# A change to a kernel

A Trainium2 kernel in Tile for eight cores. Each change is traced through the code before it is run; then its result is given, and at the end why.

## The inputs

From the reference program:

~~~python
kernel_name = 'mk_adaln_ffn_d1_seqx_r4_23ee62'
~~~

The reference program's inputs, by name, type and shape, before any split over the cores:

~~~text
x: bfloat16 [2, 1024, 256]
cond_256: bfloat16 [2, 64]
L0_cond_q_right: bfloat16 [4, 64]
L0_cond_spectral_gate: bfloat16 [1, 1, 1, 64]
L0_ffn_Wr: bfloat16 [8, 256]
L0_ffn_W1: bfloat16 [8, 256, 1024]
L0_ffn_b1: bfloat16 [8, 1024]
L0_ffn_W2: bfloat16 [8, 1024, 256]
L0_ffn_b2: bfloat16 [8, 256]
~~~

## The kernel

This version passes the check below.

~~~python
import numpy as np
import concourse.bass as bass
import concourse.tile as tile
from concourse import mybir
from concourse.libnrt import (
    PhysicalAddress,
    get_dma_mask_from_physical,
    logical_to_physical_core_id,
)
BF = mybir.dt.bfloat16
F32 = mybir.dt.float32
ALU = mybir.AluOpType
ACTF = mybir.ActivationFunctionType
AX = mybir.AxisListType
ET = mybir.EngineType
GROUPS = [list(range(8))]
EPS = 1e-8
E7 = 7
def input_shard_spec():
    return {"x": ("core_a", ("core_b", "hbm"), None)}
def _sign_table():
    s = np.array([[0, -1, -1, -1], [1, 0, -1, 1], [1, 1, 0, -1], [1, -1, 1, 0]], float)
    r = np.zeros((4, 4, 4))
    which = [[0, 1, 2, 3], [1, 0, 3, 2], [2, 3, 0, 1], [3, 2, 1, 0]]
    sign = [[1, -1, -1, -1], [1, 1, 1, -1], [1, -1, 1, 1], [1, 1, -1, 1]]
    conj = [1, -1, -1, -1]
    for i in range(4):
        for j in range(4):
            n = which[i][j]
            r[i, j, n] = sign[i][j] * conj[n]
    both = np.stack([r, np.einsum("im,mjn->ijn", s, r)])
    tab = np.zeros((2, 2, 2, 4, 4))
    for jj in range(2):
        for k in range(2):
            tab[jj, :, k] = both[:, :, 2 * k + jj, :]
    return tab
def _constants():
    import ml_dtypes
    c = np.zeros((128, 128 + 64), np.float32)
    c[:, :128] = np.eye(128)
    c[:, 128:192] = np.concatenate([np.eye(64), np.eye(64)])
    tab = _sign_table().reshape(2, 2, 2, 2, 2, 4)
    tab = tab.transpose(1, 5, 0, 3, 2, 4).reshape(8, 16)
    words = np.zeros((128, 16), np.float32)
    words[:8] = tab
    both = np.concatenate([c.astype(ml_dtypes.bfloat16).view(np.uint16), words.view(np.uint16)], axis=1)
    return both.view(ml_dtypes.bfloat16)
def kernel(tc, ins, outs):
    nc = tc.nc
    x, cond, qr, gate = ins["x"], ins["cond_256"], ins["L0_cond_q_right"], ins["L0_cond_spectral_gate"]
    wr, w1, b1, w2, b2 = (ins["L0_ffn_" + n] for n in ("Wr", "W1", "b1", "W2", "b2"))
    consts = nc.inline_tensor(_constants(), name="consts")
    out_v = outs[0][:, :, :].flatten().rearrange("(r p i f) -> p r i f", r=8, p=128, i=2)
    engines = {ET.PE, ET.Activation, ET.DVE, ET.Pool, ET.SP}
    with (
        tc.sbuf_pool(name="sb", bufs=1) as sb,
        tc.psum_pool(name="ps", bufs=1) as ps,
        tc.manual_schedule(engines=engines),
    ):
        hb = [[ps.tile([128, 4, 128], F32, name=f"h{i}{g}") for g in range(2)] for i in range(2)]
        y = ps.tile([128, 2, 256], F32, name="y")
        xps = ps.tile([128, 2, 256], F32, name="xps")
        rps = ps.tile([128, 2, 256], F32, name="rps")
        mi = ps.tile([128, 64], F32, name="mi")
        mps, nps, tps, lps = mi[:, 0:8], mi[:, 8:11], mi[:, 16:40], mi[:, 40:56]
        nc.scalar.preload_act_table(ACTF.Gelu)
        r8 = sb.tile([8, 64], BF, name="r8")
        nc.sync.dma_start(r8[:], qr[None, :, :].broadcast_to([2, 4, 64]))
        a8 = sb.tile([8, 64], BF, name="a8")
        nc.scalar.dma_start(a8[:], cond[:, None, :].broadcast_to([2, 4, 64]))
        ct = sb.tile([128, 224], BF, name="ct")
        nc.gpsimd.dma_start(ct[:], consts[:, :])
        xt = sb.tile([128, 2, 256], BF, name="xt")
        nc.sync.dma_start(xt[:], x[:, :, :].flatten().rearrange("(p i d) -> p i d", p=128, i=2))
        w1t = sb.tile([128, 2, 1024], BF, name="w1t")
        w1v = w1[E7, :, :].rearrange("(k p) f -> p k f", k=2)
        nc.scalar.dma_start(w1t[:, :, 0:512], w1v[:, :, 0:512])
        nc.sync.dma_start(w1t[:, :, 512:1024], w1v[:, :, 512:1024])
        w2t = sb.tile([128, 8, 256], BF, name="w2t")
        w2v = w2[E7, :, :].rearrange("(k p) d -> p k d", k=8)
        nc.scalar.dma_start(w2t[:, 0:4], w2v[:, 0:4])
        nc.sync.dma_start(w2t[:, 4:8], w2v[:, 4:8])
        grow = sb.tile([1, 2, 64], BF, name="grow")
        nc.gpsimd.dma_start(grow[:], gate[0, 0, :, None, :].broadcast_to([1, 2, 64]))
        wz = sb.tile([128, 256], BF, name="wz")
        nc.vector.memset(wz[:], 0.0)
        b1r = sb.tile([128, 128], BF, name="b1r")
        nc.vector.memset(b1r[:], 0.0)
        nc.gpsimd.dma_start(b1r[0:8, :], b1[E7, :].rearrange("(k p) -> k p", k=8))
        wrr = sb.tile([8, 256], BF, name="wrr")
        nc.gpsimd.dma_start(wrr[:], wr[:, :])
        b2r = sb.tile([1, 256], BF, name="b2r")
        nc.gpsimd.dma_start(b2r[:], b2[E7 : E7 + 1, :])
        mhalf = sb.tile([128, 1], F32, name="mhalf")
        nc.gpsimd.memset(mhalf[:], -0.5)
        p4 = sb.tile([8, 4, 64], F32, name="p4")
        nc.vector.memset(p4[:], 0.0)
        ones = sb.tile([1, 128], BF, name="ones")
        nc.vector.memset(ones[:], 1.0)
        nw = sb.tile([8, 2], F32, name="nw")
        nc.vector.memset(nw[:, 0:1], 0.25)
        nc.vector.memset(nw[:, 1:2], 0.5)
        ident = ct[:, 0:128]
        mask = ct[:, 128:192]
        tab = ct[:].bitcast(F32)[0:8, 96:112]
        def warm(n):
            for _ in range(n):
                nc.tensor.matmul(rps[:, 0, :], wz[:, 0:128], wz[:], start=True, stop=True)
        warm(WARM[0])
        sqa = sb.tile([8, 2, 64], F32, name="sqa")
        sqr = sb.tile([8, 2, 64], F32, name="sqr")
        nc.scalar.square(sqr[:], r8[:, None, :].broadcast_to([8, 2, 64]))
        nc.scalar.square(sqa[:], a8[:, None, :].broadcast_to([8, 2, 64]))
        nc.vector.tensor_tensor(
            p4[:, 0:4:3, :], a8[:, None, :].broadcast_to([8, 2, 64]), r8[:, None, :].broadcast_to([8, 2, 64]), ALU.mult
        )
        flat = "p a b -> p (a b)"
        for jj in range(2):
            nc.tensor.matmul(
                mps, p4[:, 2 * jj : 2 * jj + 2, :].rearrange(flat), tab[:, 8 * jj : 8 * jj + 8], start=(jj == 0), stop=(jj == 1)
            )
        nc.tensor.matmul(nps[:, 0:1], sqa[:].rearrange(flat), nw[:, 0:1], start=True, stop=True)
        nc.tensor.matmul(nps[:, 1:2], sqr[:].rearrange(flat), nw[:, 1:2], start=True, stop=True)
        nc.tensor.matmul(nps[:, 2:3], grow[:].rearrange(flat), ones[:, 0:1], start=True, stop=True)
        for k in range(2):
            for i in range(2):
                nc.tensor.matmul(
                    xps[:, k, 128 * i : 128 * i + 128],
                    xt[:, i, 128 * k : 128 * k + 128],
                    ident,
                    start=True,
                    stop=True,
                )
        xT = sb.tile([128, 2, 256], BF, name="xT")
        nc.scalar.copy(xT[:, 0], xps[:, 0])
        rot = sb.tile([128, 2, 2, 2, 64], BF, name="rot")
        n2 = sb.tile([128, 1], F32, name="n2")
        n3 = sb.tile([128, 1], F32, name="n3")
        rs = sb.tile([128, 1], F32, name="rs")
        s = sb.tile([128, 1], F32, name="s")
        def make_rot(o):
            nc.vector.tensor_tensor(
                rot[:, o].rearrange("p k i c -> p (k i) c"),
                mask[:, None, :].broadcast_to([128, 4, 64]),
                mps[:, 4 * o : 4 * o + 4, None].broadcast_to([128, 4, 64]),
                ALU.mult,
            )
        make_rot(0)
        nc.vector.tensor_scalar(n2[:], nps[:, 0:1], EPS, None, ALU.add)
        nc.vector.scalar_tensor_tensor(n3[:], nps[:, 1:2], EPS, n2[:], ALU.add, ALU.mult)
        nc.gpsimd.tensor_tensor(rs[:], n3[:], mhalf[:], ALU.pow)
        make_rot(1)
        nc.vector.tensor_copy(xT[:, 1], xps[:, 1])
        nc.vector.tensor_scalar(s[:], nps[:, 2:3], rs[:], None, ALU.mult)
        for i in range(2):
            for g in range(2):
                nc.tensor.matmul(
                    hb[i][g][:], b1r[:], ident[:, 4 * g : 4 * g + 4, None].broadcast_to([128, 4, 128]), start=True, stop=False
                )
        xr = sb.tile([128, 2, 256], BF, name="xr")
        wrT = sb.tile([128, 2, 8], BF, name="wrT")
        def rotate(o):
            for k in range(2):
                nc.tensor.matmul(
                    rps[:, o, :],
                    rot[:, o, k].rearrange(flat),
                    xT[:, k, :],
                    start=(k == 0),
                    stop=(k == 1),
                )
        rotate(0)
        nc.scalar.mul(xr[:, 0], rps[:, 0], s[:])
        rotate(1)
        for k in range(2):
            nc.tensor.matmul(tps[:, 8 * k : 8 * k + 8], wrr[:, 128 * k : 128 * k + 128], ident[0:8, 0:8], start=True, stop=True)
        nc.tensor.matmul(y[:], ones[:], b2r[:, None, :].broadcast_to([1, 2, 256]), start=True, stop=False)
        nc.vector.tensor_scalar(wrT[:], tps[:, 0:16].rearrange("p (k e) -> p k e", k=2), 0.5, None, ALU.mult)
        nc.vector.tensor_scalar(xr[:, 1], rps[:, 1], s[:], None, ALU.mult)
        hT = sb.tile([128, 2, 8, 128], BF, name="hT")
        def first(i, g, k, f):
            nc.tensor.matmul(
                hb[i][g][:, f, :],
                w1t[:, k, 512 * g + 128 * f : 512 * g + 128 * f + 128],
                xr[:, k, 128 * i : 128 * i + 128],
                start=False,
                stop=(k == 1 and f == 3),
            )
        def act(i, g):
            nc.scalar.activation(hT[:, i, 4 * g : 4 * g + 4, :], hb[i][g][:], ACTF.Gelu)
        def second(i, g):
            for f in range(4 * g, 4 * g + 4):
                nc.tensor.matmul(y[:, i, :], hT[:, i, f, :], w2t[:, f, :], start=False, stop=(i == 1 and f == 7))
        for g in range(2):
            for f in range(4):
                first(0, g, 0, f)
        for i in range(2):
            for k in range(2):
                nc.tensor.matmul(
                    lps[:, 8 * i : 8 * i + 8], xr[:, k, 128 * i : 128 * i + 128], wrT[:, k, :], start=(k == 0), stop=(k == 1)
                )
        for g in range(2):
            for f in range(4):
                first(0, g, 1, f)
        act(0, 0)
        mx = sb.tile([128, 2], F32, name="mx")
        l3 = lps.rearrange("p (i e) -> p i e", i=2)
        nc.vector.tensor_reduce(mx[:], l3, AX.X, ALU.max)
        u = sb.tile([128, 2, 8], F32, name="u")
        for i in range(2):
            nc.scalar.activation(u[:, i], l3[:, i], ACTF.Tanh, scale=-1.0, bias=mx[:, i : i + 1])
        act(0, 1)
        v = sb.tile([128, 2, 8], F32, name="v")
        nc.vector.tensor_scalar(v[:], u[:], 1.0, None, ALU.add)
        nc.vector.reciprocal(v[:], v[:])
        nc.vector.tensor_scalar(v[:], v[:], 2.0, -1.0, ALU.mult, ALU.add)
        se = sb.tile([128, 2], F32, name="se")
        nc.vector.tensor_reduce(se[:], v[:], AX.X, ALU.add)
        nc.vector.reciprocal(se[:], se[:])
        p7 = sb.tile([128, 2], F32, name="p7")
        nc.vector.tensor_tensor(p7[:], v[:, :, E7], se[:], ALU.mult)
        for k in range(2):
            for f in range(4):
                first(1, 0, k, f)
        second(0, 0)
        act(1, 0)
        second(0, 1)
        for k in range(2):
            for f in range(4):
                first(1, 1, k, f)
        act(1, 1)
        second(1, 0)
        second(1, 1)
        yo = [sb.tile([128, 256], BF, name=f"yo{i}") for i in range(2)]
        for i in range(2):
            nc.vector.scalar_tensor_tensor(yo[i][:], y[:, i, :], p7[:, i : i + 1], xt[:, i, :], ALU.mult, ALU.add)
        near = [sb.tile([128, 3, 256], BF, name=f"near{i}") for i in range(2)]
        far = [sb.tile([128, 4, 256], BF, name=f"far{i}") for i in range(2)]
        with tc.collective(replica_groups=GROUPS, shared_outs=[t[:] for t in near + far], sems=4) as cc:
            masks = _masks()
            count = [bin(m).count("1") for m in masks]
            for arm in tc.SwitchCoreId([ET.Pool], n=256):
                rank = arm.logical % 8
                if rank == 0:
                    cc.wait_entry_barrier(synchronizes=[])
                    for i in range(2):
                        cc.wait_inc(cc.sems[2 * i], sum(count[1:4]), acquire=[near[i][:]])
                        cc.wait_inc(cc.sems[2 * i + 1], sum(count[4:8]), acquire=[far[i][:]])
                else:
                    dst = PhysicalAddress.from_phys(
                        logical_to_physical_core_id(arm.logical - rank, arm.node_id_4, trn_type="TRN2"),
                        node_id=arm.node_id_4,
                    )
                    for i in range(2):
                        cc.remote_dma(
                            near[i][:, rank - 1, :] if rank < 4 else far[i][:, rank - 4, :],
                            yo[i][:],
                            remote_sem=cc.sems[2 * i + (rank >= 4)],
                            pid=dst.pnc,
                            routing_id=dst.rid,
                            dma_engine_mask=masks[rank],
                        )
        for arm in tc.SwitchCoreId([ET.SP], n=256):
            if arm.logical % 8 == 0:
                for i in range(2):
                    nc.sync.dma_start(out_v[:, 0, i, :], yo[i][:])
                    nc.sync.dma_start(out_v[:, 1:4, i, :], near[i][:])
                    nc.sync.dma_start(out_v[:, 4:8, i, :], far[i][:])
WARM = [10]
def _masks():
    masks = []
    for r in range(8):
        m = 0xFFFF
        for node in range(4):
            for lg in range(0, 128, 8):
                ps = logical_to_physical_core_id(lg + r, node, trn_type="TRN2")
                pd = logical_to_physical_core_id(lg, node, trn_type="TRN2")
                m &= get_dma_mask_from_physical(ps, pd)
        masks.append(m)
    return masks
~~~

## The check

Each version is built for the chip and then run in the instruction-level simulator with its race detector on. The run must end, and the outputs must be finite and agree with the reference within bounds. A version can fail by a data race, a semaphore race, a deadlock, NaN or inf, wrong values, a read of memory that it has not written, or a refusal by the build. The simulator fills memory that was never written with NaN and refuses most reads of bytes that still belong to an earlier tile. Tile gives a tile its slot at its first write; tiles of one tag take their slots in the order in which the code first writes them, while other ready work may be reordered; a deadlock over slots is found when the kernel is built.

## Change 1, to the kernel above

~~~diff
--- before.py
+++ after.py
@@ -36,15 +36,8 @@
     return tab
 def _constants():
     import ml_dtypes
-    c = np.zeros((128, 128 + 64), np.float32)
-    c[:, :128] = np.eye(128)
-    c[:, 128:192] = np.concatenate([np.eye(64), np.eye(64)])
     tab = _sign_table().reshape(2, 2, 2, 2, 2, 4)
-    tab = tab.transpose(1, 5, 0, 3, 2, 4).reshape(8, 16)
-    words = np.zeros((128, 16), np.float32)
-    words[:8] = tab
-    both = np.concatenate([c.astype(ml_dtypes.bfloat16).view(np.uint16), words.view(np.uint16)], axis=1)
-    return both.view(ml_dtypes.bfloat16)
+    return tab.transpose(1, 5, 0, 3, 2, 4).reshape(8, 16).astype(ml_dtypes.bfloat16)
 def kernel(tc, ins, outs):
     nc = tc.nc
     x, cond, qr, gate = ins["x"], ins["cond_256"], ins["L0_cond_q_right"], ins["L0_cond_spectral_gate"]
@@ -52,41 +45,45 @@
     consts = nc.inline_tensor(_constants(), name="consts")
     out_v = outs[0][:, :, :].flatten().rearrange("(r p i f) -> p r i f", r=8, p=128, i=2)
     engines = {ET.PE, ET.Activation, ET.DVE, ET.Pool, ET.SP}
+    flat = "p a b -> p (a b)"
     with (
         tc.sbuf_pool(name="sb", bufs=1) as sb,
         tc.psum_pool(name="ps", bufs=1) as ps,
         tc.manual_schedule(engines=engines),
     ):
         hb = [[ps.tile([128, 4, 128], F32, name=f"h{i}{g}") for g in range(2)] for i in range(2)]
-        y = ps.tile([128, 2, 256], F32, name="y")
-        xps = ps.tile([128, 2, 256], F32, name="xps")
+        y = [ps.tile([128, 256], F32, name=f"y{i}") for i in range(2)]
         rps = ps.tile([128, 2, 256], F32, name="rps")
         mi = ps.tile([128, 64], F32, name="mi")
-        mps, nps, tps, lps = mi[:, 0:8], mi[:, 8:11], mi[:, 16:40], mi[:, 40:56]
+        xps = hb[1][1][:].rearrange("p (k i) t -> p k (i t)", k=2)
+        mps, cps, gps, tps, lps = mi[:, 0:8], mi[:, 8:14], mi[:, 14:15], mi[:, 16:32], mi[:, 32:48]
+        wz = sb.tile([128, 256], BF, name="wz")
+        nc.vector.memset(wz[:], 0.0)
+        ident = sb.tile([128, 128], BF, name="ident")
+        nc.vector.memset(ident[:], 1.0)
+        nc.gpsimd.affine_select(ident[:], ident[:], [[-1, 128]], ALU.is_equal, 0.0, base=0, channel_multiplier=1)
         nc.scalar.preload_act_table(ACTF.Gelu)
-        r8 = sb.tile([8, 64], BF, name="r8")
-        nc.sync.dma_start(r8[:], qr[None, :, :].broadcast_to([2, 4, 64]))
-        a8 = sb.tile([8, 64], BF, name="a8")
-        nc.scalar.dma_start(a8[:], cond[:, None, :].broadcast_to([2, 4, 64]))
-        ct = sb.tile([128, 224], BF, name="ct")
-        nc.gpsimd.dma_start(ct[:], consts[:, :])
         xt = sb.tile([128, 2, 256], BF, name="xt")
         nc.sync.dma_start(xt[:], x[:, :, :].flatten().rearrange("(p i d) -> p i d", p=128, i=2))
+        r8 = sb.tile([8, 64], BF, name="r8")
+        nc.scalar.dma_start(r8[:], qr[None, :, :].broadcast_to([2, 4, 64]))
+        a8 = sb.tile([8, 64], BF, name="a8")
+        nc.sync.dma_start(a8[:], cond[:, None, :].broadcast_to([2, 4, 64]))
+        b1r = sb.tile([128, 128], BF, name="b1r")
+        nc.vector.memset(b1r[:], 0.0)
+        nc.scalar.dma_start(b1r[0:8, :], b1[E7, :].rearrange("(k p) -> k p", k=8))
+        tab = sb.tile([8, 16], BF, name="tab")
+        nc.gpsimd.dma_start(tab[:], consts[:, :])
         w1t = sb.tile([128, 2, 1024], BF, name="w1t")
         w1v = w1[E7, :, :].rearrange("(k p) f -> p k f", k=2)
-        nc.scalar.dma_start(w1t[:, :, 0:512], w1v[:, :, 0:512])
-        nc.sync.dma_start(w1t[:, :, 512:1024], w1v[:, :, 512:1024])
+        nc.sync.dma_start(w1t[:, :, 0:512], w1v[:, :, 0:512])
+        nc.scalar.dma_start(w1t[:, :, 512:1024], w1v[:, :, 512:1024])
+        grow = sb.tile([1, 64], BF, name="grow")
+        nc.gpsimd.dma_start(grow[:], gate[0, 0, :, :])
         w2t = sb.tile([128, 8, 256], BF, name="w2t")
         w2v = w2[E7, :, :].rearrange("(k p) d -> p k d", k=8)
-        nc.scalar.dma_start(w2t[:, 0:4], w2v[:, 0:4])
-        nc.sync.dma_start(w2t[:, 4:8], w2v[:, 4:8])
-        grow = sb.tile([1, 2, 64], BF, name="grow")
-        nc.gpsimd.dma_start(grow[:], gate[0, 0, :, None, :].broadcast_to([1, 2, 64]))
-        wz = sb.tile([128, 256], BF, name="wz")
-        nc.vector.memset(wz[:], 0.0)
-        b1r = sb.tile([128, 128], BF, name="b1r")
-        nc.vector.memset(b1r[:], 0.0)
-        nc.gpsimd.dma_start(b1r[0:8, :], b1[E7, :].rearrange("(k p) -> k p", k=8))
+        nc.sync.dma_start(w2t[:, 0:4], w2v[:, 0:4])
+        nc.scalar.dma_start(w2t[:, 4:8], w2v[:, 4:8])
         wrr = sb.tile([8, 256], BF, name="wrr")
         nc.gpsimd.dma_start(wrr[:], wr[:, :])
         b2r = sb.tile([1, 256], BF, name="b2r")
@@ -95,112 +92,116 @@
         nc.gpsimd.memset(mhalf[:], -0.5)
         p4 = sb.tile([8, 4, 64], F32, name="p4")
         nc.vector.memset(p4[:], 0.0)
+        q4 = sb.tile([8, 4, 64], BF, name="q4")
+        nc.vector.memset(q4[:], 0.0)
         ones = sb.tile([1, 128], BF, name="ones")
         nc.vector.memset(ones[:], 1.0)
-        nw = sb.tile([8, 2], F32, name="nw")
-        nc.vector.memset(nw[:, 0:1], 0.25)
-        nc.vector.memset(nw[:, 1:2], 0.5)
-        ident = ct[:, 0:128]
-        mask = ct[:, 128:192]
-        tab = ct[:].bitcast(F32)[0:8, 96:112]
+        mask = sb.tile([128, 64], BF, name="mask")
+        nc.vector.tensor_tensor(mask[:], ident[:, 0:64], ident[:, 64:128], ALU.add)
         def warm(n):
             for _ in range(n):
                 nc.tensor.matmul(rps[:, 0, :], wz[:, 0:128], wz[:], start=True, stop=True)
-        warm(WARM[0])
-        sqa = sb.tile([8, 2, 64], F32, name="sqa")
-        sqr = sb.tile([8, 2, 64], F32, name="sqr")
-        nc.scalar.square(sqr[:], r8[:, None, :].broadcast_to([8, 2, 64]))
-        nc.scalar.square(sqa[:], a8[:, None, :].broadcast_to([8, 2, 64]))
+        def transpose_x(i, k):
+            nc.tensor.matmul(
+                xps[:, k, 128 * i : 128 * i + 128], xt[:, i, 128 * k : 128 * k + 128], ident[:], start=True, stop=True
+            )
+        def bias(i, g, part):
+            nc.tensor.matmul(
+                hb[i][g][:, 2 * part : 2 * part + 2, :],
+                b1r[:],
+                ident[:, 4 * g + 2 * part : 4 * g + 2 * part + 2, None].broadcast_to([128, 2, 128]),
+                start=(part == 0),
+                stop=False,
+            )
+        warm(9)
+        transpose_x(0, 0)
+        transpose_x(1, 0)
+        nc.tensor.matmul(cps[:, 2:6], r8[:, None, :].broadcast_to([8, 2, 64]), ident[0:8, 0:4], start=True, stop=True)
+        nc.tensor.matmul(cps[:, 0:2], a8[:, None, :].broadcast_to([8, 2, 64]), ident[0:8, 0:8:4], start=True, stop=True)
+        transpose_x(0, 1)
+        transpose_x(1, 1)
+        warm(1)
+        bias(0, 0, 0)
         nc.vector.tensor_tensor(
             p4[:, 0:4:3, :], a8[:, None, :].broadcast_to([8, 2, 64]), r8[:, None, :].broadcast_to([8, 2, 64]), ALU.mult
         )
-        flat = "p a b -> p (a b)"
-        for jj in range(2):
-            nc.tensor.matmul(
-                mps, p4[:, 2 * jj : 2 * jj + 2, :].rearrange(flat), tab[:, 8 * jj : 8 * jj + 8], start=(jj == 0), stop=(jj == 1)
-            )
-        nc.tensor.matmul(nps[:, 0:1], sqa[:].rearrange(flat), nw[:, 0:1], start=True, stop=True)
-        nc.tensor.matmul(nps[:, 1:2], sqr[:].rearrange(flat), nw[:, 1:2], start=True, stop=True)
-        nc.tensor.matmul(nps[:, 2:3], grow[:].rearrange(flat), ones[:, 0:1], start=True, stop=True)
-        for k in range(2):
-            for i in range(2):
+        hi = p4[:].bitcast(BF).rearrange("p a (c two) -> p a c two", two=2)[:, :, :, 1]
+        nc.vector.tensor_tensor(q4[:, 0:4:3, :], p4[:, 0:4:3, :], hi[:, 0:4:3, :], ALU.subtract)
+        step = 0
+        for part in (hi, q4[:]):
+            for jj in range(2):
                 nc.tensor.matmul(
-                    xps[:, k, 128 * i : 128 * i + 128],
-                    xt[:, i, 128 * k : 128 * k + 128],
-                    ident,
-                    start=True,
-                    stop=True,
+                    mps, part[:, 2 * jj : 2 * jj + 2, :], tab[:, 8 * jj : 8 * jj + 8], start=(step == 0), stop=(step == 3)
                 )
+                step += 1
+        nc.tensor.matmul(gps, grow[:, None, :].broadcast_to([1, 2, 64]), ones[:, 0:1], start=True, stop=True)
+        bias(0, 0, 1)
+        bias(0, 1, 0)
+        sq = sb.tile([128, 6], F32, name="sq")
+        nrm = sb.tile([128, 2], F32, name="nrm")
         xT = sb.tile([128, 2, 256], BF, name="xT")
+        nc.scalar.activation(sq[:, 0:2], cps[:, 0:2], ACTF.Square, accum_out=nrm[:, 0:1])
+        nc.scalar.activation(sq[:, 2:6], cps[:, 2:6], ACTF.Square, accum_out=nrm[:, 1:2])
         nc.scalar.copy(xT[:, 0], xps[:, 0])
-        rot = sb.tile([128, 2, 2, 2, 64], BF, name="rot")
         n2 = sb.tile([128, 1], F32, name="n2")
         n3 = sb.tile([128, 1], F32, name="n3")
         rs = sb.tile([128, 1], F32, name="rs")
         s = sb.tile([128, 1], F32, name="s")
-        def make_rot(o):
+        nc.vector.tensor_copy(xT[:, 1], xps[:, 1])
+        nc.vector.tensor_scalar(n2[:], nrm[:, 0:1], EPS, None, ALU.add)
+        nc.vector.scalar_tensor_tensor(n3[:], nrm[:, 1:2], EPS, n2[:], ALU.add, ALU.mult)
+        nc.gpsimd.tensor_tensor(rs[:], n3[:], mhalf[:], ALU.pow)
+        rot = sb.tile([128, 2, 2, 2, 64], BF, name="rot")
+        for o in range(2):
             nc.vector.tensor_tensor(
                 rot[:, o].rearrange("p k i c -> p (k i) c"),
                 mask[:, None, :].broadcast_to([128, 4, 64]),
                 mps[:, 4 * o : 4 * o + 4, None].broadcast_to([128, 4, 64]),
                 ALU.mult,
             )
-        make_rot(0)
-        nc.vector.tensor_scalar(n2[:], nps[:, 0:1], EPS, None, ALU.add)
-        nc.vector.scalar_tensor_tensor(n3[:], nps[:, 1:2], EPS, n2[:], ALU.add, ALU.mult)
-        nc.gpsimd.tensor_tensor(rs[:], n3[:], mhalf[:], ALU.pow)
-        make_rot(1)
-        nc.vector.tensor_copy(xT[:, 1], xps[:, 1])
-        nc.vector.tensor_scalar(s[:], nps[:, 2:3], rs[:], None, ALU.mult)
-        for i in range(2):
-            for g in range(2):
-                nc.tensor.matmul(
-                    hb[i][g][:], b1r[:], ident[:, 4 * g : 4 * g + 4, None].broadcast_to([128, 4, 128]), start=True, stop=False
-                )
+        nc.vector.tensor_scalar(s[:], gps, rs[:], None, ALU.mult)
         xr = sb.tile([128, 2, 256], BF, name="xr")
         wrT = sb.tile([128, 2, 8], BF, name="wrT")
-        def rotate(o):
+        def rotate(o, i):
+            cols = slice(128 * i, 128 * i + 128)
             for k in range(2):
                 nc.tensor.matmul(
-                    rps[:, o, :],
-                    rot[:, o, k].rearrange(flat),
-                    xT[:, k, :],
-                    start=(k == 0),
-                    stop=(k == 1),
+                    rps[:, o, cols], rot[:, o, k].rearrange(flat), xT[:, k, cols], start=(k == 0), stop=(k == 1)
                 )
-        rotate(0)
-        nc.scalar.mul(xr[:, 0], rps[:, 0], s[:])
-        rotate(1)
+        for o in range(2):
+            for i in range(2):
+                rotate(o, i)
+        for i in range(2):
+            cols = slice(128 * i, 128 * i + 128)
+            nc.scalar.mul(xr[:, 0, cols], rps[:, 0, cols], s[:])
+            nc.vector.tensor_scalar(xr[:, 1, cols], rps[:, 1, cols], s[:], None, ALU.mult)
+        bias(0, 1, 1)
         for k in range(2):
             nc.tensor.matmul(tps[:, 8 * k : 8 * k + 8], wrr[:, 128 * k : 128 * k + 128], ident[0:8, 0:8], start=True, stop=True)
-        nc.tensor.matmul(y[:], ones[:], b2r[:, None, :].broadcast_to([1, 2, 256]), start=True, stop=False)
-        nc.vector.tensor_scalar(wrT[:], tps[:, 0:16].rearrange("p (k e) -> p k e", k=2), 0.5, None, ALU.mult)
-        nc.vector.tensor_scalar(xr[:, 1], rps[:, 1], s[:], None, ALU.mult)
+        nc.vector.tensor_scalar(wrT[:], tps.rearrange("p (k e) -> p k e", k=2), 0.5, None, ALU.mult)
         hT = sb.tile([128, 2, 8, 128], BF, name="hT")
-        def first(i, g, k, f):
-            nc.tensor.matmul(
-                hb[i][g][:, f, :],
-                w1t[:, k, 512 * g + 128 * f : 512 * g + 128 * f + 128],
-                xr[:, k, 128 * i : 128 * i + 128],
-                start=False,
-                stop=(k == 1 and f == 3),
-            )
+        def first(i, g):
+            for k in range(2):
+                for f in range(4):
+                    nc.tensor.matmul(
+                        hb[i][g][:, f, :],
+                        w1t[:, k, 512 * g + 128 * f : 512 * g + 128 * f + 128],
+                        xr[:, k, 128 * i : 128 * i + 128],
+                        start=False,
+                        stop=(k == 1 and f == 3),
+                    )
         def act(i, g):
             nc.scalar.activation(hT[:, i, 4 * g : 4 * g + 4, :], hb[i][g][:], ACTF.Gelu)
         def second(i, g):
             for f in range(4 * g, 4 * g + 4):
-                nc.tensor.matmul(y[:, i, :], hT[:, i, f, :], w2t[:, f, :], start=False, stop=(i == 1 and f == 7))
-        for g in range(2):
-            for f in range(4):
-                first(0, g, 0, f)
+                nc.tensor.matmul(y[i][:], hT[:, i, f, :], w2t[:, f, :], start=False, stop=(f == 7))
+        first(0, 0)
         for i in range(2):
             for k in range(2):
                 nc.tensor.matmul(
                     lps[:, 8 * i : 8 * i + 8], xr[:, k, 128 * i : 128 * i + 128], wrT[:, k, :], start=(k == 0), stop=(k == 1)
                 )
-        for g in range(2):
-            for f in range(4):
-                first(0, g, 1, f)
+        first(0, 1)
         act(0, 0)
         mx = sb.tile([128, 2], F32, name="mx")
         l3 = lps.rearrange("p (i e) -> p i e", i=2)
@@ -218,21 +219,23 @@
         nc.vector.reciprocal(se[:], se[:])
         p7 = sb.tile([128, 2], F32, name="p7")
         nc.vector.tensor_tensor(p7[:], v[:, :, E7], se[:], ALU.mult)
-        for k in range(2):
-            for f in range(4):
-                first(1, 0, k, f)
+        bias(1, 0, 0)
+        bias(1, 0, 1)
+        first(1, 0)
+        act(1, 0)
+        for i in range(2):
+            nc.tensor.matmul(y[i][:], ones[:], b2r[:], start=True, stop=False)
+        bias(1, 1, 0)
+        bias(1, 1, 1)
         second(0, 0)
-        act(1, 0)
         second(0, 1)
-        for k in range(2):
-            for f in range(4):
-                first(1, 1, k, f)
+        first(1, 1)
         act(1, 1)
         second(1, 0)
         second(1, 1)
         yo = [sb.tile([128, 256], BF, name=f"yo{i}") for i in range(2)]
         for i in range(2):
-            nc.vector.scalar_tensor_tensor(yo[i][:], y[:, i, :], p7[:, i : i + 1], xt[:, i, :], ALU.mult, ALU.add)
+            nc.vector.scalar_tensor_tensor(yo[i][:], y[i][:], p7[:, i : i + 1], xt[:, i, :], ALU.mult, ALU.add)
         near = [sb.tile([128, 3, 256], BF, name=f"near{i}") for i in range(2)]
         far = [sb.tile([128, 4, 256], BF, name=f"far{i}") for i in range(2)]
         with tc.collective(replica_groups=GROUPS, shared_outs=[t[:] for t in near + far], sems=4) as cc:
@@ -265,7 +268,6 @@
                     nc.sync.dma_start(out_v[:, 0, i, :], yo[i][:])
                     nc.sync.dma_start(out_v[:, 1:4, i, :], near[i][:])
                     nc.sync.dma_start(out_v[:, 4:8, i, :], far[i][:])
-WARM = [10]
 def _masks():
     masks = []
     for r in range(8):
~~~

### Trace

1. The diff in order.
 - `_constants` shrinks to an [8,16] bf16 sign table.
 - `flat` moves up.
 - PSUM: `y` becomes two tiles, and `xps` becomes a view of `hb[1][1]`. The slices of `mi` move: mps 0:8, cps 8:14, gps 14:15, tps 16:32, lps 32:48.
 - `ident` is made by memset and `affine_select`; `mask` is a DVE add; `tab` has its own tile.
 - DMAs change queue. `grow` becomes [1,64], `q4` is new, and `nw`, `sqa`, `sqr` go.
 - Bias matmuls are split into halves. Norms come from `cps` with ACT Square and `accum_out`. `mps` is a bf16 high/low sum.
 - Rotation is split per `i`, `first` is regrouped, and the PE order changes.
 - `yo` reads `y[i]`; `WARM` goes.

2. PSUM banks. `hb` takes 4, `y0` and `y1` pad to one each, `rps` 1, `mi` 1. That is 8 of 8. No separate `xps` tile remains, so the space fits exactly.

3. The `xps` view. `hb[1][1]` is [128,4,128]; `"p (k i) t -> p k (i t)"` with k=2 gives [128,2,256], where i steps by 128 and t by 1 over 128, so (i t) merges. Could the alias lose data? The four `transpose_x` matmuls each carry `start=True, stop=True`; a start clears bits over the bank, not data, as the Trainium skill states under PSUM, so earlier quarters survive. `scalar.copy(xT[:, 0], xps[:, 0])` and `tensor_copy(xT[:, 1], xps[:, 1])` read it. The next writer is `bias(1, 1, 0)`, later in program order and on the same tile, so the write-after-read dependency is tracked. The ACT and DVE reads share a bank of one tensor, and Tile serializes any same-bank pair of engines within a tensor. Closed.

4. Split bias. `bias(0,0,0)` writes f=0..1 with start and clears the whole bank's bits; `bias(0,0,1)` writes f=2..3 with `start=False`. Does it add to stale data? Columns 256:512 have clear bits after part 0, and no other matmul touches `hb[0][0]` between, so it overwrites. For `hb[0][1]`, part 0 comes before the `mps` reads and part 1 after the rotations; again no intervening start in that bank. `hb[1][0]` and `hb[1][1]` run back to back. The rhs is ident columns 4g+2part and the next, so column f picks row f of `b1r`: f=0..3 for g=0, 4..7 for g=1. All rows of `b1r` are zeroed before its DMA fills 0:8. `first(i,g)` then adds with bits set. Values hold.

5. Groups in `mi`. `cps[:,2:6]`, then `cps[:,0:2]`, are each complete matmuls. The `mps` group is steps 0..3: start at 0, stop at 3, no other start in the bank between. `gps` starts afterwards; `mps` is complete, only its bits clear. tps k=0, k=1 are single matmuls. For lps, i=0 does k=0,1, then i=1; no group is open across another start. The columns end at 48 of 64. No partial sum is overwritten.

6. Identity. `memset(ident, 1.0)` on DVE precedes `affine_select` with pattern [-1,128], multiplier 1, base 0: the value is p − j. Elements where it equals 0 keep 1.0, others get 0.0. The select is in place on equal shapes, within each core's own partitions. `mask` adds columns 0:64 and 64:128: row 0 gives column 0, row 70 gives column 6, matching the old concatenation of two eye(64).

7. Norms. Does dropping the weights 0.25 and 0.5 change the sums? `a8` rows 0..3 are cond row 0 and 4..7 row 1; `ident[0:8, 0:8:4]` selects rows 0 and 4, so two squares are summed. The old form summed eight and multiplied by 0.25: the same. `r8` repeats four rows twice; `ident[0:8, 0:4]` selects rows 0..3, against eight times 0.5. Equal. The identity product is exact for bf16. Square writes `sq` in fp32 and the sum to `nrm[:, 0:1]` and `nrm[:, 1:2]`, which DVE reads as `n2`, `n3`. The Trainium skill says ACTIVATE can give an accumulator output, and PSUM input is allowed.

8. High/low split. `p4[:].bitcast(BF)` is [8,4,128]; index 1 of each pair is the upper half of the little-endian fp32, a truncated bf16. `q4` rows 0 and 3 hold p4 − hi; rows 1 and 2 are memset to zero, and `hi` there is zero too. The residual kept in bf16 leaves error near 2^-16. The signs are −1, 0 or 1: for a fixed j and n only one m contributes to the einsum, so bf16 `tab` is exact. Step pairs hi jj=0,1, then q4 jj=0,1 use `tab[:, 0:8]` and `tab[:, 8:16]`, as before.

9. Operand legality. New stationary operands are `part[:, 2*jj : 2*jj + 2, :]` (hi steps 128 and 2, mergeable to 128 columns at step 2) and broadcasts `r8[:, None, :]`, `a8`, `grow` as [.,2,64] with a zero step. The earlier code flattened its stationary operands and physically duplicated `grow`. Is an unflattened or zero-step one refused? Partitions come from dim 0, the later dims are element steps, and 128 columns result. A 2-byte start offset is element-aligned for bf16. The Trainium skill puts the fast weight load's column step limit between −1,023 and 1,024, which step 2 meets; it does not say how a zero outer step is chunked. A small doubt stays here.

10. Rotation. `rotate(o,i)` starts and stops k=0,1 within each half before the next; the four outputs fill `rps`. Later starts clear bits only. ACT and DVE then read disjoint columns of one bank, serialized by Tile. All of `xr` is written by four instructions before `first` and `lps` read it, i=0 first.

11. Order and `y`. `y[i]` bias starts precede `second(0,0)`; each bank has a single start, then eight accumulations, stop at f=7. In PE order, `first(1,0)` waits only on earlier work, `second(0,0)` on `act(0,0)`, `second(1,0)` on `act(1,0)`. ACT order is act(0,0), Tanh twice, act(0,1), act(1,0), act(1,1), consistent with it. Pool's `pow` waits on DVE `n3`, issued before, and no later Pool item feeds `n3`. No cycle. The collective is untouched, and no use of `WARM` remains.

12. Forecast: no fault is established. The riskiest access is the `xps` alias of `hb[1][1]`, closed by `bias(1, 1, 0)` following the `xT` copies on the same tile. The residual risk is a build refusal of the zero-step stationary operands.

Verdict before the run: it passes the check (chance of passing: 77 in 100).

### Result

The version was refused by the build.

~~~text
AssertionError: matmul: the stationary operand (lhsT) lowers to [[64, 8], [0, 2], [1, 64]], which must be a [K, M] pattern with exactly one free dimension (got 3 dims including the partition dim); slice or rearrange lhsT so its free dims merge (the compiler back end: "RHS AP can only have one free dimension")
~~~

## Trying a fix

The message says that a stationary operand lowers to `[[64, 8], [0, 2], [1, 64]]`, where one free dimension is allowed. Step 9 left this open: 64 is the row of `r8` and `a8`, 8 their partitions, and `[0, 2]` is the step 0 of `broadcast_to([8, 2, 64])`, which cannot merge with `[1, 64]`. The `grow` matmul has the same slip.

~~~diff
--- before.py
+++ after.py
@@ -79,6 +79,6 @@
         nc.sync.dma_start(w1t[:, :, 0:512], w1v[:, :, 0:512])
         nc.scalar.dma_start(w1t[:, :, 512:1024], w1v[:, :, 512:1024])
-        grow = sb.tile([1, 64], BF, name="grow")
-        nc.gpsimd.dma_start(grow[:], gate[0, 0, :, :])
+        grow = sb.tile([1, 2, 64], BF, name="grow")
+        nc.gpsimd.dma_start(grow[:], gate[0, 0, :, None, :].broadcast_to([1, 2, 64]))
         w2t = sb.tile([128, 8, 256], BF, name="w2t")
         w2v = w2[E7, :, :].rearrange("(k p) d -> p k d", k=8)
@@ -114,9 +114,13 @@
                 stop=False,
             )
+        rr = sb.tile([8, 2, 64], BF, name="rr")
+        nc.vector.tensor_copy(rr[:], r8[:, None, :].broadcast_to([8, 2, 64]))
+        aa = sb.tile([8, 2, 64], BF, name="aa")
+        nc.vector.tensor_copy(aa[:], a8[:, None, :].broadcast_to([8, 2, 64]))
         warm(9)
         transpose_x(0, 0)
         transpose_x(1, 0)
-        nc.tensor.matmul(cps[:, 2:6], r8[:, None, :].broadcast_to([8, 2, 64]), ident[0:8, 0:4], start=True, stop=True)
-        nc.tensor.matmul(cps[:, 0:2], a8[:, None, :].broadcast_to([8, 2, 64]), ident[0:8, 0:8:4], start=True, stop=True)
+        nc.tensor.matmul(cps[:, 2:6], rr[:].rearrange(flat), ident[0:8, 0:4], start=True, stop=True)
+        nc.tensor.matmul(cps[:, 0:2], aa[:].rearrange(flat), ident[0:8, 0:8:4], start=True, stop=True)
         transpose_x(0, 1)
         transpose_x(1, 1)
@@ -132,8 +136,8 @@
             for jj in range(2):
                 nc.tensor.matmul(
-                    mps, part[:, 2 * jj : 2 * jj + 2, :], tab[:, 8 * jj : 8 * jj + 8], start=(step == 0), stop=(step == 3)
+                    mps, part[:, 2 * jj : 2 * jj + 2, :].rearrange(flat), tab[:, 8 * jj : 8 * jj + 8], start=(step == 0), stop=(step == 3)
                 )
                 step += 1
-        nc.tensor.matmul(gps, grow[:, None, :].broadcast_to([1, 2, 64]), ones[:, 0:1], start=True, stop=True)
+        nc.tensor.matmul(gps, grow[:].rearrange(flat), ones[:, 0:1], start=True, stop=True)
         bias(0, 0, 1)
         bias(0, 1, 0)
~~~

`rr`, `aa` and `grow` now hold both copies, so each flattens to 128 columns at step 1. The `hi` slices flatten to step 2, since 64 times 2 is 128, and those of `q4` to step 1. The two DVE copies wait only for DMAs, so no cycle arises, and the two tiles are small. A second fault may remain in the parts the build had not reached, such as `accum_out` or the step-2 operand. Chance of passing: 80 in 100.

The patched version passed the check.

The run bears out the cause: the patch cures the fault for the check. It was not run on a chip. No run tested the `part` flattening alone. "The two DVE copies wait only for DMAs" is too narrow: in DVE order they also follow the `mask` add, which needs `affine_select`. The norm matmuls thus give up reading `r8` and `a8` directly, and `grow` its single copy. DMAs could fill `rr` and `aa` instead, untried.

## Why change 1 failed

The deciding rule comes from the message: the free dims of `lhsT` must merge into one. Two dims, each of count above 1, merge only where the outer step equals the inner step times the inner count, and a repeat at step 0 over a row at step 1 cannot meet that. Before the change, `sqa`, `sqr` and `grow` held real copies and went through `.rearrange(flat)`. The `part` slices are mergeable either way; whether the builder would merge them unflattened was not run.

On a chip. The build refuses this version, so no program exists and nothing reaches a chip.

The trace in hindsight. Step 9 went wrong. It asked "Is an unflattened or zero-step one refused?" and answered that "the later dims are element steps, and 128 columns result". Counting the columns was taken to settle legality, without checking that the free dims merge into one. The step applied that test to `hi` alone ("mergeable to 128 columns at step 2") and then turned to the fast-weight-load step limit, a condition for a faster mode.

The earlier kernel gave a strong hint. It broadcast `r8` and `a8` only as inputs of `square` and `tensor_tensor`, stored the squares in `sqa` and `sqr`, duplicated `grow` by DMA, and applied `.rearrange(flat)` before `sqa`, `sqr` and `grow` became stationary. Its zero-step matmul operands, such as `b2r[:, None, :]`, were moving ones.

Step 12 did name this refusal as the residual risk but ranked it below a pass. The counts of steps 2 and 7 hold, and the patched version passed with both left as they were, apart from the source of the stationary operands. Step 8 overstates one error, without bearing on the refusal: a product of two bf16 values has at most 16 significant bits, `hi` keeps the top 8, and the rest fits bf16 exactly, underflow aside.

To carry over. When a change feeds a broadcast or sliced view straight into a matmul as the stationary operand, check that its free dims merge into a single step; an outer zero-step repeat of a row whose own step is not zero does not, even where the same form is accepted as the moving operand.
